# A change to a kernel

A Trainium2 kernel in Tile for eight cores. Each change is traced through the code before it is run; then its result is given, and at the end why.

## The inputs

The reference program's inputs, by name, type and shape, before any split over the cores:

~~~text
x: bfloat16 [64, 256, 128]
adj: bfloat16 [256, 256]
L0_gnn_w3_w: bfloat16 [128, 256]
L0_gnn_w3_b: bfloat16 [128]
L0_gnn_u3_w: bfloat16 [128, 128]
L0_gnn_u3_b: bfloat16 [128]
L0_gnn_w4_w: bfloat16 [128, 256]
L0_gnn_w4_b: bfloat16 [128]
L0_gnn_w5_w: bfloat16 [128, 256]
L0_gnn_w5_b: bfloat16 [128]
L0_gnn_u5_w: bfloat16 [128, 128]
L0_gnn_u5_b: bfloat16 [128]
L1_gnn_Theta1: bfloat16 [640, 128]
L1_gnn_bias: bfloat16 [128]
L2_gnn_weight: bfloat16 [128, 128]
L2_gnn_bias: bfloat16 [128]
L3_gnn_b_lin: bfloat16 [256]
L3_gnn_a: bfloat16 [256]
~~~

## The kernel

This version passes the check below.

~~~python
import concourse.tile as tile
from concourse import mybir
AL = mybir.AluOpType
AF = mybir.ActivationFunctionType
BF = mybir.dt.bfloat16
F32 = mybir.dt.float32
I32 = mybir.dt.int32
AX = mybir.AxisListType
GROUPS = [[0],[1],[2],[3],[4,5],[6,7]]
class Buf:
    def __init__(self, kind, owner=None):
        self.kind, self.owner = kind, owner
        self.slot = self.t = None
        self.writers, self.readers, self.open = [], [], False
class Op:
    def __init__(self, eng, cost, fn, reads, writes, prio, after=()):
        self.eng, self.cost, self.fn, self.prio, self.mode = eng, cost, fn, prio, "full"
        self.bufs = list(dict.fromkeys(list(reads) + list(writes)))
        deps = list(after)
        for b in reads:
            deps += b.writers
        for b in writes:
            deps += b.writers + b.readers
        for b in reads:
            b.readers.append(self)
        for b in writes:
            b.writers.append(self)
        self.deps = list(dict.fromkeys(d for d in deps if d is not self))
        self.end = None
        self.group = int(prio) - 10 if 10.0 <= prio < 20.0 else None
class Ext:
    eng = "ext"
    def __init__(self, end):
        self.end = end
SLACK = 0.1
LAT = {"ext": 0.0, "PE": 0.2, "ACT": 0.17, "DVE": 0.16, "Pool": 0.17, "DMA": 1.1}
class Sched:
    def __init__(self):
        self.slots, self.free = {}, {}
        self.t = dict.fromkeys(["PE", "ACT", "DVE", "Pool", "DMA"], 0.0)
        self.pending, self.order, self.held = [], [], {}
        self.sources = []
        self.started = False
        self.crit = 10.0
        self.chain_slots, self.chaining = [], False
        self.mode = "full"
    def op(self, eng, cost, fn, reads=(), writes=(), prio=10.0, after=()):
        o = Op(eng, cost, fn, reads, writes, prio, after)
        self.pending.append(o)
        return o
    def can_alloc(self, b):
        n = len(self.free[b.kind])
        if b.kind == "P" and b.owner is not None:
            lead = b.owner == min((o.group for o in self.pending if o.group is not None), default=None)
            return n >= ((1 if lead else 2) if self.held.get(b.owner) else (2 if lead else 4))
        return n >= 1
    def ready(self, o):
        r = 0.0
        for d in o.deps:
            if d.end is None:
                return None
            r = max(r, d.end + (0.0 if d.eng == o.eng != "Pool" else LAT[d.eng] + (SLACK if self.started else 0.0)))
        for b in o.bufs:
            if b.slot is None:
                if not self.can_alloc(b):
                    return None
                r = max(r, min(self.free[b.kind])[0])
        return r
    def place(self, o, eng, start):
        for b in o.bufs:
            if b.slot is None:
                fr = self.free[b.kind]
                pick = min(fr)
                fr.remove(pick)
                b.slot = pick[1]
                b.t = self.slots[b.kind][b.slot]
                if b.kind == "P":
                    self.held[b.owner] = self.held.get(b.owner, 0) + 1
        cost = o.cost[eng] if isinstance(o.cost, dict) else o.cost
        if eng == "PE":
            if o.mode != self.mode:
                cost += 0.11
            self.mode = o.mode
        o.eng, o.end = eng, start + cost
        self.t[eng] = o.end
        self.order.append(o)
        if o in self.pending:
            self.pending.remove(o)
        for b in o.bufs:
            self.maybe_release(b)
    def maybe_release(self, b):
        users = b.writers + b.readers
        if b.slot is None or b.open or any(u.end is None for u in users) or getattr(b, "done", False):
            return
        b.done = True
        when = max(u.end + LAT[u.eng] for u in users)
        if self.chaining and b.kind == "P" and b.slot >= 4:
            self.chain_slots.append(when)
        else:
            self.free[b.kind].append((when, b.slot))
        if b.kind == "P":
            self.held[b.owner] -= 1
    def run(self):
        while True:
            best = None
            for o in self.pending:
                r = self.ready(o)
                if r is None:
                    continue
                if isinstance(o.eng, tuple):
                    engs = o.eng[:1] if self.started else o.eng
                else:
                    engs = (o.eng,)
                eng = min(engs, key=lambda e: max(r, self.t[e]) + (o.cost[e] if isinstance(o.cost, dict) else o.cost))
                s = max(r, self.t[eng])
                pr = o.prio
                if eng == "PE" and o.group is not None and self.started:
                    pr = 3.0 + 0.1 * o.group
                key = (round(s, 3), pr)
                if best is None or key < best[0]:
                    best = (key, o, eng, s)
            for src in self.sources:
                got = src(self)
                if got is not None:
                    s, eng, make = got
                    key = (round(s, 3), 4.0 if eng == "PE" else 1000.0)
                    if best is None or key < best[0]:
                        best = (key, make, eng, s)
            if best is None:
                break
            key, o, eng, s = best
            if not self.started and isinstance(o, Op) and o.prio != self.crit:
                c = o.cost[eng] if isinstance(o.cost, dict) else o.cost
                for q in self.pending:
                    if q.prio == self.crit and (q.eng == eng or (isinstance(q.eng, tuple) and q.eng[0] == eng)):
                        r = self.ready(q)
                        if r is not None and r < s + c:
                            o, s = q, max(r, self.t[eng])
                            break
            if not isinstance(o, Op):
                o = o()
            self.place(o, eng, s)
        assert not self.pending, [(o.eng, o.prio) for o in self.pending[:10]]
    def emit(self):
        for o in self.order:
            if o.fn is not None:
                o.fn(o.eng)
def ca(n, ptr=0, src=61):
    return (src + n) / 1200 + 0.093 * ptr
def cd(n):
    return (66 + n) / 960
def cm(n):
    return n / 1950
def input_shard_spec():
    return {"x": (("core_a", "core_b", "hbm"), None, None)}
def kernel(tc, ins, outs):
    nc = tc.nc
    out = outs[0]
    NB = 8
    group_of = {b: (g, i) for g, bs in enumerate(GROUPS) for i, b in enumerate(bs)}
    S = Sched()
    with (
        tc.sbuf_pool(name="const", bufs=1) as cp,
        tc.sbuf_pool(name="state", bufs=1) as sp,
        tc.psum_pool(name="pp", bufs=1) as pp,
    ):
        for kind, n, cols, dt in [("R", 9, 4096, BF), ("A", 5, 2048, BF), ("T", 30, 512, BF), ("D", 2, 1024, BF), ("U", 4, 512, F32), ("C", 16, 8, F32), ("O", 8, 256, BF)]:
            S.slots[kind] = [sp.tile([128, cols], dt, name=f"{kind}{i}") for i in range(n)]
            S.free[kind] = [(0.0, i) for i in range(n)]
        S.slots["P"] = [pp.tile([128, 512], F32, name=f"bank{i}") for i in range(8)]
        chain = S.slots["P"][4:]
        S.free["P"] = [(0.0, i) for i in range(8)]
        every = [sp.tile([128, 8, 2, 128], BF, name=f"every{b}") for b in range(NB)]
        xv = ins["x"][:, :, :].rearrange("b (k p) d -> p b k d", p=128)
        arrive, n_load = {}, 0
        def load(key, dst, src, dur=0.2):
            nonlocal n_load
            nc.sync.dma_start(out=dst, in_=src)
            arrive[key] = Ext(max(2.3, 2.3 + 0.37 * n_load + dur))
            n_load += 1
        xN = [sp.tile([128, len(bs), 2, 128], BF, name=f"xN{g}") for g, bs in enumerate(GROUPS)]
        adjN = cp.tile([128, 2, 256], BF, name="adjN")
        adjE = cp.tile([128, 2, 256], BF, name="adjE")
        wraw = cp.tile([128, 8, 128], BF, name="wraw")
        bias_raw = cp.tile([128, 11], BF, name="bias_raw")
        theta = cp.tile([128, 5, 128], BF, name="theta")
        w2l = cp.tile([128, 128], BF, name="w2l")
        b2row = cp.tile([128, 128], BF, name="b2row")
        blrow = cp.tile([128, 256], BF, name="blrow")
        def load_x(g):
            load(f"x{g}", xN[g][:], xv[:, GROUPS[g][0]:GROUPS[g][-1] + 1])
        def load_w(nm):
            src = ins[f"L0_gnn_{nm}_w"][:, :]
            if nm[0] == "w":
                i = int(nm[1]) - 3
                load(nm, wraw[:, 2 * i:2 * i + 2, :], src.rearrange("o (s d) -> o s d", s=2))
            else:
                load(nm, wraw[:, 6 if nm == "u3" else 7, :], src)
        def load_b(i, nm):
            load(nm, bias_raw[:, i:i + 1], ins[nm][:].rearrange("(p o) -> p o", o=1))
        def row(ap, n):
            return ap.rearrange("(o d) -> o d", o=1).broadcast_to([128, n])
        load_x(0)
        load("adjN", adjN[:], ins["adj"][:, :].rearrange("(t p) w -> p t w", p=128))
        for nm in ["w4", "u3", "w3", "w5", "u5"]:
            load_w(nm)
        for i, nm in enumerate(["L0_gnn_w3_b", "L0_gnn_u3_b", "L0_gnn_w4_b", "L0_gnn_w5_b", "L0_gnn_u5_b"]):
            load_b(i, nm)
        for g in range(1, len(GROUPS)):
            load_x(g)
        load("theta", theta[:], ins["L1_gnn_Theta1"][:, :].rearrange("(s f) o -> f s o", f=128))
        load_b(5, "L1_gnn_bias")
        load_b(6, "L2_gnn_bias")
        load("w2l", w2l[:], ins["L2_gnn_weight"][:, :])
        load("b2row", b2row[:], row(ins["L2_gnn_bias"][:], 128))
        load("bl", bias_raw[:, 7:9], ins["L3_gnn_b_lin"][:].rearrange("(h p) -> p h", p=128))
        load("a", bias_raw[:, 9:11], ins["L3_gnn_a"][:].rearrange("(h p) -> p h", p=128))
        load("adjE", adjE[:], ins["adj"][:, :].rearrange("(p k) w -> p k w", k=2))
        load("blrow", blrow[:], row(ins["L3_gnn_b_lin"][:], 256))
        ident = cp.tile([128, 128], BF, name="ident")
        cent = cp.tile([128, 128], BF, name="cent")
        id125 = cp.tile([128, 128], BF, name="id125")
        idhalf = cp.tile([128, 128], BF, name="idhalf")
        meanm = cp.tile([128, 128], BF, name="meanm")
        onesm = cp.tile([128, 128], BF, name="onesm")
        halfm = cp.tile([128, 128], BF, name="halfm")
        mhalf = cp.tile([128, 4], F32, name="mhalf")
        def diag(t, base, fill):
            nc.gpsimd.memset(t[:], base)
            nc.gpsimd.affine_select(out=t[:], in_=t[:], compare_op=AL.not_equal, fill=fill,
                                    base=0, pattern=[[-1, 128]], channel_multiplier=1)
        diag(ident, 0.0, 1.0)
        diag(cent, -1.0 / 128, 1.0 - 1.0 / 128)
        nc.vector.memset(meanm[:], 1.0 / 128)
        nc.vector.memset(mhalf[:], -0.5)
        diag(idhalf, 0.0, 0.5)
        nidhalf = cp.tile([128, 128], BF, name="nidhalf")
        diag(nidhalf, 0.0, -0.5)
        diag(id125, 0.0, 1.25)
        nc.gpsimd.memset(onesm[:], 1.0)
        nc.gpsimd.memset(halfm[:], 0.5)
        SEL = cp.tile([128, 16, 2], BF, name="SEL")
        DEL = cp.tile([128, 16, 2], BF, name="DEL")
        NEG = cp.tile([128, 1, 2], BF, name="NEG")
        for r in range(4):
            nc.gpsimd.tensor_copy(SEL[32 * r:32 * r + 32].rearrange("p m k -> p (m k)"), ident[32 * r:32 * r + 32, 32 * r:32 * r + 32])
        nc.gpsimd.tensor_copy(DEL[:, 0:1], SEL[:, 0:1])
        nc.gpsimd.tensor_tensor(DEL[:, 1:16], SEL[:, 1:16], SEL[:, 0:15], AL.subtract)
        nc.gpsimd.tensor_scalar(NEG[:], SEL[:, 15:16], -1.0, None, AL.mult)
        bias = cp.tile([128, 11], F32, name="bias")
        bz = cp.tile([128, 3], F32, name="bz")
        nbl = cp.tile([128, 2], F32, name="nbl")
        b1 = bias[:, 5:6]
        b2 = bias[:, 6:7]
        Z = cp.tile([128, 2, 63], BF, name="Z")
        nc.gpsimd.memset(Z[:], 0.0)
        L = cp.tile([128, 2, 128], BF, name="L")
        nc.gpsimd.memset(L[:], 0.25)
        adjT = cp.tile([128, 2, 256], BF, name="adjT")
        wT = cp.tile([128, 5, 128], BF, name="wT")
        th = cp.tile([128, 3, 128], BF, name="th")
        tht = cp.tile([128, 128], F32, name="tht")
        consts = Ext(3.0)
        arr = lambda *k: [consts] + [arrive[x] for x in k]
        ready = {}
        def f_adjT(p):
            for s in range(2):
                for t in range(2):
                    nc.tensor.matmul(p.t[:, t * 256 + s * 128:t * 256 + (s + 1) * 128], adjN[:, s, t * 128:(t + 1) * 128], ident[:], start=True, stop=True, skip_group_check=True)
        def setup_adjT():
            p = Buf("P")
            S.op("PE", cm(512), lambda e: f_adjT(p), [], [p], 9.0, arr("adjN"))
            ready["adjT"] = [S.op("DVE", cd(512), lambda e: nc.vector.tensor_copy(adjT[:].rearrange("p t n -> p (t n)"), p.t[:]), [p], [], 9.0)]
        def setup_w(key, dst, parts):
            p = Buf("P")
            def fn(e):
                for i, (srcs, idm) in enumerate(parts):
                    for j, x in enumerate(srcs):
                        nc.tensor.matmul(p.t[:, i * 128:(i + 1) * 128], wraw[:, x, :], idm[:], start=j == 0, stop=j == len(srcs) - 1, skip_group_check=True)
            n = len(parts) * 128
            S.op("PE", cm(2 * n), fn, [], [p], 10.05, arr(*key))
            o = S.op("DVE", cd(n), lambda e: nc.vector.tensor_copy(dst, p.t[:, 0:n].rearrange("p (a b) -> p a b", b=128)), [p], [], 10.05)
            for k in key:
                ready[k] = [o]
        def f_bias0(e):
            nc.vector.tensor_copy(bias[:, 0:5], bias_raw[:, 0:5])
            nc.vector.tensor_tensor(bz[:, 0:1], bias[:, 0:1], bias[:, 1:2], AL.add)
            nc.vector.tensor_tensor(bz[:, 1:2], bias[:, 2:3], bias[:, 1:2], AL.add)
            nc.vector.tensor_tensor(bz[:, 2:3], bias[:, 3:4], bias[:, 4:5], AL.add)
            nc.vector.tensor_scalar(bz[:, 0:2], bz[:, 0:2], 0.5, None, AL.mult)
        def f_bias1(e):
            nc.vector.tensor_copy(bias[:, 5:11], bias_raw[:, 5:11])
            nc.vector.tensor_scalar(nbl[:], bias[:, 7:9], -1.0, None, AL.mult)
            for h in range(2):
                nc.vector.tensor_copy(Z[:, h, 31:32], bias_raw[:, 9 + h:10 + h])
                nc.vector.tensor_scalar(L[:, h, :], L[:, h, :], bias[:, 9 + h:10 + h], None, AL.mult)
        def f_th(e):
            nc.gpsimd.tensor_tensor(th[:, 1, :], theta[:, 1, :], theta[:, 3, :], AL.add)
            nc.gpsimd.tensor_tensor(tht[:], theta[:, 2, :], theta[:, 4, :], AL.add)
            nc.gpsimd.tensor_tensor(th[:, 0, :], theta[:, 0, :], tht[:], AL.subtract)
            nc.gpsimd.tensor_tensor(th[:, 2, :], tht[:], tht[:], AL.add)
        setup_adjT()
        setup_w(("w4", "u3"), wT[:, 1:4:2, :], [((2, 3), ident), ((6,), ident)])
        setup_w(("w3",), wT[:, 0:1, :], [((0, 1), ident)])
        setup_w(("w5", "u5"), wT[:, 2:5:2, :], [((4, 5), ident), ((7,), idhalf)])
        ready["bz"] = [S.op("DVE", 0.37, f_bias0, [], [], 10.05, arr("L0_gnn_w3_b", "L0_gnn_u3_b", "L0_gnn_w4_b", "L0_gnn_w5_b", "L0_gnn_u5_b"))]
        ready["bias"] = [S.op("DVE", 0.7, f_bias1, [], [], 10.06, arr("L1_gnn_bias", "L2_gnn_bias", "bl", "a"))]
        ready["th"] = [S.op("Pool", 1.55, f_th, [], [], 10.06, arr("theta"))]
        T_ = lambda: Buf("T")
        C_ = lambda: Buf("C")
        xF, h4T, h4N = {}, {}, {}
        def mmseq(ps, terms):
            for i, (lhsT, rhs) in enumerate(terms):
                nc.tensor.matmul(ps, lhsT, rhs, start=i == 0, stop=i == len(terms) - 1, skip_group_check=True)
        def front(g):
            GB = len(GROUPS[g])
            T, Q = GB * 256, GB * 2
            pr = 10.0 + g
            qs = [slice(q * 128, (q + 1) * 128) for q in range(Q)]
            P_ = lambda: Buf("P", owner=g)
            def nb(b, q):
                return b.t[:, q * 128:(q + 1) * 128]
            def pe(cols, fn, reads, dst, needs=()):
                S.op("PE", cm(cols), lambda e: fn(), reads, [dst], pr, [o for k in needs for o in ready.get(k) or [arrive[k]]])
            def gemm(terms, needs=()):
                p = P_()
                if g > 1:
                    pe(T * len(terms), lambda: mmseq(p.t[:, 0:T], [(w, x.t[:, 0:T]) for w, x in terms]), [x for _, x in terms], p, needs)
                    return p
                for i, (w, x) in enumerate(terms):
                    pe(T, lambda i=i, w=w, x=x: nc.tensor.matmul(p.t[:, 0:T], w, x.t[:, 0:T], start=i == 0, stop=i == len(terms) - 1, skip_group_check=True), [x], p, needs)
                return p
            def perq(terms, reads, p=None):
                p = p or P_()
                def fn():
                    for q in range(Q):
                        mmseq(p.t[:, qs[q]], [f(q) for f in terms])
                def one(i, f):
                    for q in range(Q):
                        lhsT, rhs = f(q)
                        nc.tensor.matmul(p.t[:, qs[q]], lhsT, rhs, start=i == 0 and q == 0, stop=i == len(terms) - 1, skip_group_check=True)
                if len(reads) == len(terms) and g <= 1:
                    for i, f in enumerate(terms):
                        pe(T, lambda i=i, f=f: one(i, f), [reads[i]], p)
                else:
                    pe(T * len(terms), fn, reads, p)
                return p
            def evac(p, dst=None, fast=True):
                dst = dst or T_()
                def fn(e):
                    (nc.scalar.copy if e == "ACT" else nc.vector.tensor_copy)(dst.t[:, 0:T], p.t[:, 0:T])
                S.op(("ACT", "DVE"), {"ACT": ca(T), "DVE": cd(T)}, fn, [p], [dst], pr)
                return dst
            def act(p, func, bias=None, scale=1.0, needs=()):
                dst = T_()
                kw = {} if bias is None else {"bias": bias}
                S.op("ACT", ca(T, bias is not None), lambda e: nc.scalar.activation(dst.t[:, 0:T], p.t[:, 0:T], func, scale=scale, **kw), [p], [dst], pr, [o for k in needs for o in ready[k]])
                return dst
            def tt(a, b, op, pool=False):
                dst = T_()
                eng = "Pool" if pool else "DVE"
                S.op(eng, 0.08 + T / 600 if pool else cd(T / 2), lambda e: (nc.gpsimd if pool else nc.vector).tensor_tensor(dst.t[:, 0:T], a.t[:, 0:T], b.t[:, 0:T], op), [a, b], [dst], pr)
                return dst
            def rsqrt(sq, col, fl, op, vp):
                def fn():
                    for q in range(Q):
                        nc.tensor.matmul(vp.t[:, q:q + 1], sq.t[:, qs[q]], col, start=True, stop=True, skip_group_check=True)
                pe(60 * Q, fn, [sq], vp)
                v, rs = C_(), C_()
                S.op("DVE", 0.075, lambda e: nc.vector.tensor_scalar(v.t[:, 0:Q], vp.t[:, 0:Q], fl, None, op), [vp], [v], pr)
                S.op("Pool", 0.32 + 0.165 * Q, lambda e: nc.gpsimd.tensor_tensor(rs.t[:, 0:Q], v.t[:, 0:Q], mhalf[:, 0:Q], AL.pow), [v], [rs], pr)
                return rs
            def q3(ap):
                return ap.rearrange("p (q d) -> p q d", d=128)
            def scaled(x, rs, func):
                dst = T_()
                if g == 0:
                    op0, v = (AL.max, 0.0) if func == AF.Relu else (AL.mult, 1.0)
                    S.op("DVE", cd(T), lambda e: nc.vector.scalar_tensor_tensor(
                        q3(dst.t[:, 0:T]), q3(x.t[:, 0:T]), v, rs.t[:, 0:Q].unsqueeze(2).broadcast_to([128, Q, 128]), op0, AL.mult), [x, rs], [dst], pr)
                for q in range(Q if g else 0):
                    S.op("ACT", ca(128, 1), lambda e, q=q: nc.scalar.activation(nb(dst, q), x.t[:, qs[q]], func, scale=rs.t[:, q:q + 1]), [x, rs], [dst], pr)
                return dst
            def layernorm(xs):
                xc = gemm([(cent[:], x) for x in xs])
                sq = act(xc, AF.Square)
                xn = perq([lambda q, x=x: (x.t[:, qs[q]], cent[:]) for x in xs], xs)
                rs = rsqrt(sq, meanm[:, 0:1], 1e-5, AL.add, xc)
                dn = scaled(xn, rs, AF.Relu)
                p = perq([lambda q: (nb(dn, q), ident[:])], [dn])
                return evac(p), dn
            def agg(hN, A):
                p = P_()
                def fn():
                    for b in range(GB):
                        mmseq(p.t[:, b * 256:(b + 1) * 256], [(nb(hN, 2 * b + t), A[:, t, :]) for t in range(2)])
                pe(2 * T, fn, [hN], p, ["adjT"])
                return p
            p = P_()
            def xt():
                for q in range(Q):
                    nc.tensor.matmul(p.t[:, qs[q]], xN[g][:, q // 2, q % 2, :], ident[:], start=True, stop=True, skip_group_check=True)
            pe(T, xt, [], p, [f"x{g}"])
            xT = evac(p)
            hT, hN = layernorm([xT])
            for step in range(5):
                mT = evac(agg(hN, adjT))
                r = act(gemm([(wT[:, 3, :], hT), (wT[:, 1, :], mT)], ["w4"]), AF.Tanh, bz[:, 1:2], 0.5, ["bz"])
                z = act(gemm([(wT[:, 3, :], hT), (wT[:, 0, :], mT)], ["w3"]), AF.Tanh, bz[:, 0:1], 0.5)
                rh = tt(r, hT, AL.mult)
                hv = act(gemm([(wT[:, 2, :], mT), (wT[:, 4, :], hT), (wT[:, 4, :], rh)], ["w5"]), AF.Tanh, bz[:, 2:3])
                if g > 99:
                    parts = [hT, hv, tt(tt(hv, hT, AL.subtract), z, AL.mult)]
                    if step < 4:
                        hT = evac(gemm([(idhalf[:], x) for x in parts]))
                        hN = evac(perq([lambda q, x=hT: (nb(x, q), ident[:])], [hT]))
                    else:
                        xT = evac(gemm([(ident[:], xT)] + [(idhalf[:], x) for x in parts]))
                    continue
                zh = tt(z, hT, AL.mult, pool=g > 0)
                zv = tt(z, hv, AL.mult)
                parts = [(hT, idhalf), (zh, nidhalf), (hv, idhalf), (zv, idhalf)]
                if step < 4:
                    hN = evac(perq([lambda q, x=x, i=i: (x.t[:, qs[q]], i[:]) for x, i in parts], [x for x, _ in parts]))
                    hT = evac(gemm([(i[:], x) for x, i in parts]))
                else:
                    xT = evac(gemm([(ident[:], xT)] + [(i[:], x) for x, i in parts]))
            h, hn = layernorm([xT])
            m = agg(hn, adjN)
            m2 = P_()
            def nat_agg(hn=hn):
                for b in range(GB):
                    for k in range(2):
                        mmseq(m2.t[:, (2 * b + k) * 128:(2 * b + k + 1) * 128],
                              [(adjN[:, t, k * 128:(k + 1) * 128], nb(hn, 2 * b + t)) for t in range(2)])
            pe(2 * T, nat_agg, [hn], m2)
            x1n = evac(m2)
            x1 = evac(m)
            x2 = evac(agg(x1n, adjN))
            o1 = act(gemm([(th[:, 0, :], h), (th[:, 1, :], x1), (th[:, 2, :], x2)], ["th"]), AF.Relu, b1, needs=["bias"])
            h, hn = layernorm([xT, o1])
            y = evac(agg(hn, adjT))
            ps = gemm([(w2l[:], h), (w2l[:], y)], ["w2l", "b2row", "adjE", "blrow"])
            sq = act(ps, AF.Square, b2)
            yn = perq([lambda q: (meanm[:], b2row[:]), lambda q: (nb(h, q), w2l[:]), lambda q: (nb(y, q), w2l[:])], [h, y])
            rs = rsqrt(sq, onesm[:, 0:1], 1e-24, AL.max, ps)
            yb = scaled(yn, rs, AF.Identity)
            px = perq([lambda q, x=xT: (ident[:], nb(x, q)), lambda q: (ident[:], nb(o1, q)), lambda q: (nb(yb, q), ident[:])], [xT, o1, yb])
            xF[g] = evac(px)
            h4T[g], h4N[g] = layernorm([xF[g]])
            for b_ in (xF[g], h4T[g], h4N[g]):
                b_.open = True
        class Batch:
            def __init__(self, b):
                self.b, self.left, self.units, self.prepped, self.closed = b, 64, [], False, False
                self.g, self.bl = group_of[b]
                self.m_of, self.n_red = {}, 0
            def prep(self):
                g, bl = self.g, self.bl
                pr = 1.0 + self.b * 0.1
                ups, sp_ = Buf("P"), Buf("P")
                self.sp = sp_
                hT = h4T[g]
                def lin(dst, t):
                    hb = hT.t[:, bl * 256:(bl + 1) * 256]
                    for h in range(2):
                        nc.tensor.matmul(dst.t[:, h * 256:(h + 1) * 256], adjT[:, t, h * 128:(h + 1) * 128], hb, start=True, stop=True, skip_group_check=True)
                S.op("PE", cm(512), lambda e: lin(ups, 0), [hT], [ups], pr)
                S.op("PE", cm(512), lambda e: lin(sp_, 1), [hT], [sp_], pr)
                self.nu, self.sd, self.uN = Buf("T"), Buf("D"), Buf("T" if self.chain else "U")
                self.keep = (self.nu, self.sd, self.uN) + (() if self.chain else (sp_,))
                def uv(h):
                    return ups.t[:, h * 256:(h + 1) * 256].rearrange("p (g m k) -> p g m k", k=2, g=4)
                def f_nu(h, sign):
                    lo, hi = (0, 2 * self.split[h][0]) if sign > 0 else (2 * self.split[h][0], 32 - self.split[h][2])
                    if hi > lo:
                        nv = self.nuv(h).rearrange("p m g k -> p g m k")
                        nc.scalar.activation(nv[:, :, lo:hi], uv(h)[:, :, lo:hi], AF.Identity,
                                             bias=(bias[:, 7 + h:8 + h] if sign > 0 else nbl[:, h:h + 1]), scale=float(sign))
                def f_uf(h):
                    lo = 32 - self.split[h][2]
                    if lo < 32:
                        nc.scalar.activation(self.ufv(h)[:, :, lo:32], uv(h)[:, :, lo:32], AF.Identity, bias=bias[:, 7 + h:8 + h])
                for h in range(2):
                    S.op("ACT", 0.24, lambda e, h=h: f_nu(h, 1), [ups], [self.nu], pr)
                    S.op("ACT", 0.24, lambda e, h=h: f_nu(h, -1), [ups], [self.nu], pr)
                    S.op("ACT", ca(512), lambda e, h=h: nc.scalar.copy(
                        self.sdv(h), sp_.t[:, h * 256:(h + 1) * 256].unsqueeze(2).broadcast_to([128, 256, 2])), [sp_], [self.sd], pr)
                if self.chain:
                    up = Buf("P")
                    def f_un(e):
                        for t in range(2):
                            nc.tensor.matmul(up.t[:, t * 256:(t + 1) * 256], hT.t[:, bl * 256 + t * 128:bl * 256 + (t + 1) * 128], adjT[:, 0, :], start=True, stop=False, skip_group_check=True)
                            nc.tensor.matmul(up.t[:, t * 256:(t + 1) * 256], meanm[:], blrow[:], start=False, stop=True, skip_group_check=True)
                    S.op("PE", cm(1024), f_un, [hT], [up], pr)
                    S.op("ACT", ca(512), lambda e: nc.scalar.copy(self.uN.t[:], up.t[:]), [up], [self.uN], pr)
                else:
                    for h in range(2):
                        S.op("ACT", 0.2, lambda e, h=h: f_uf(h), [ups], [self.uN], pr)
                for x in self.keep:
                    x.open = True
                self.E = Buf("P")
                self.E.open = True
                def einit():
                    Ef = self.E.t[:]
                    nc.tensor.matmul(Ef, id125[:], adjE[:].rearrange("p k j -> p j k"), start=True, stop=False, skip_group_check=True)
                    for h in range(2):
                        nc.tensor.matmul(Ef, L[:, h, :], self.sd.t[:, h * 512:(h + 1) * 512], start=False, stop=False, skip_group_check=True)
                S.op("PE", cm(1536), lambda e: einit(), [self.sd], [self.E], pr)
                self.prepped = True
            def nuv(self, h):
                return self.nu.t[:, h * 256:(h + 1) * 256].rearrange("p (m g k) -> p m g k", m=32, g=4)
            def ufv(self, h):
                return self.uN.t[:, h * 256:(h + 1) * 256].rearrange("p (g m k) -> p g m k", m=32, g=4)
            def sdv(self, h):
                return self.sd.t[:, h * 512:(h + 1) * 512].rearrange("p (j k) -> p j k", k=2)
            def reduce(self, h, m, R):
                self.n_red += 1
                for gg in range(4):
                    nc.tensor.matmul(self.E.t[32 * gg:32 * gg + 32, :], Z[:, h, 31 - m:63 - m], R[gg],
                                     start=False, stop=self.n_red == 64, skip_group_check=True, tile_position=(0, 32 * gg))
            def take(self, kind, n):
                u = (kind, len([k for k, _ in self.units if k == kind]))
                self.units.append(u)
                self.left -= n
                if self.left == 0:
                    for x in self.keep:
                        x.open = False
                        closing.append(x)
                    self.assign()
                    self.post()
                return u
            def assign(self):
                n = {k: len([1 for q, _ in self.units if q == k]) for k in ("dma", "dve", "act")}
                na = n["act"] // 2
                _, d, a = min((abs(2 * d - n["dma"]) + abs(2 * a - na), d, a) for d in range(n["dma"] + 1) for a in range(na + 1)
                              if 0 <= 16 - d - a <= n["dve"])
                self.split = [(d, 16 - d - a, 2 * a), (n["dma"] - d, n["dve"] - (16 - d - a), n["act"] - 2 * a)]
                pos = {"dma": [], "dve": [], "act": []}
                for h in range(2):
                    D, V, A = self.split[h]
                    pos["dma"].append([(h, 2 * i) for i in range(D)])
                    pos["dve"].append([(h, 2 * D + 2 * i) for i in range(V)])
                    pos["act"].append([(h, 2 * D + 2 * V + i) for i in range(A)])
                for k, (p0, p1) in pos.items():
                    for i, hm in enumerate(p0 + p1):
                        self.m_of[(k, i)] = hm
            def red2(self, u, R):
                for mm_ in range(2):
                    def fn(e, mm_=mm_):
                        h, m = self.m_of[u]
                        self.reduce(h, m + mm_, [R.t[:, (mm_ * 4 + gg) * 512:(mm_ * 4 + gg + 1) * 512] for gg in range(4)])
                    o = S.op("PE", 0.26, fn, [R], [], 5.0, after=self.E.writers[:1])
                    o.mode = "col"
                    o.bufs.append(self.E)
                    self.E.writers.append(o)
            def dma_unit(self):
                R = Buf("R")
                R.open = True
                u = ("dma", len([k for k, _ in self.units if k == "dma"]))
                def f_copy(e):
                    h, m = self.m_of[u]
                    nc.gpsimd.tensor_copy(R.t[:].bitcast(I32).rearrange("p (a j) -> p a j", a=8),
                                          self.nuv(h)[:, m:m + 2].rearrange("p m g k -> p (m g k)").bitcast(I32).unsqueeze(2).broadcast_to([128, 8, 256]))
                def f_dma(e):
                    h, m = self.m_of[u]
                    nc.gpsimd.dma_start(out=R.t[:].rearrange("p (a x) -> p a x", a=8),
                                        in_=self.sd.t[:, h * 512:(h + 1) * 512].unsqueeze(1).broadcast_to([128, 8, 512]), accum_op=AL.add)
                first = S.op("Pool", 1.83, f_copy, [self.nu], [R], 900.0)
                S.pending.remove(first)
                S.op("Pool", 0.9, f_dma, [], [R], 20.0)
                S.op("DMA", 2.91, None, [self.sd], [R], 20.0)
                rl = S.op("DVE", 1.14, lambda e: nc.vector.tensor_scalar(R.t[:], R.t[:], 0.0, None, AL.max), [], [R], 20.0)
                self.red2(u, R)
                R.open = False
                inflight.append(rl)
                self.take("dma", 2)
                return first
            def dve_unit(self):
                R = Buf("R")
                R.open = True
                u = ("dve", len([k for k, _ in self.units if k == "dve"]))
                def f(e):
                    h, m = self.m_of[u]
                    nc.vector.tensor_tensor(R.t[:].rearrange("p (a j k) -> p a j k", a=8, k=2), self.sdv(h).unsqueeze(1).broadcast_to([128, 8, 256, 2]),
                                            self.nuv(h)[:, m:m + 2].rearrange("p m g k -> p (m g) k").unsqueeze(2).broadcast_to([128, 8, 256, 2]), AL.max)
                first = S.op("DVE", 2.2, f, [self.nu, self.sd], [R], 900.0)
                S.pending.remove(first)
                self.red2(u, R)
                R.open = False
                self.take("dve", 2)
                return first
            def ptr_unit(self):
                R = Buf("A")
                R.open = True
                u = ("act", len([k for k, _ in self.units if k == "act"]))
                def f(gg, k):
                    h, m = self.m_of[u]
                    nc.scalar.activation(R.t[:].rearrange("p (g j k) -> p g j k", g=4, k=2)[:, gg, :, k], self.sp.t[:, h * 256:(h + 1) * 256],
                                         AF.Relu, bias=self.ufv(h)[:, gg, m, k:k + 1])
                ops = [S.op("ACT", 0.36, lambda e, gg=gg, k=k: f(gg, k), [self.sp, self.uN], [R], 30.0) for gg in range(4) for k in range(2)]
                def fr(e):
                    h, m = self.m_of[u]
                    self.reduce(h, m, [R.t[:, gg * 512:(gg + 1) * 512] for gg in range(4)])
                o = S.op("PE", 0.26, fr, [R], [], 5.0, after=self.E.writers[:1])
                o.mode = "col"
                o.bufs.append(self.E)
                self.E.writers.append(o)
                R.open = False
                act_live.append(ops[-1])
                self.take("act", 1)
                S.pending.remove(ops[0])
                return ops[0]
            def act_unit(self):
                R = Buf("A")
                R.open = True
                u = ("act", len([k for k, _ in self.units if k == "act"]))
                g_, bl = self.g, self.bl
                hT = h4T[g_]
                def f_chain(half):
                    h, m = self.m_of[u]
                    prev = self.m_of.get(("act", u[1] - 1))
                    for x in range(2):
                        gg = 2 * half + x
                        ps = chain[gg][:]
                        steps = []
                        if prev is None or prev[0] != h:
                            nc.tensor.matmul(ps, adjT[:, 1, h * 128:(h + 1) * 128], hT.t[:, bl * 256:(bl + 1) * 256].unsqueeze(2).broadcast_to([128, 256, 2]),
                                             start=True, stop=False, skip_group_check=True)
                            steps.append((SEL, m))
                        elif m == 16:
                            steps += [(NEG, 15), (SEL, 16)]
                        else:
                            steps.append((DEL, m))
                        for W, mm_ in steps:
                            r0 = 64 * (gg % 2) + 32 * (mm_ // 16)
                            sel = W[r0:r0 + 32, 0 if W is NEG else mm_ % 16]
                            nc.tensor.matmul(ps, self.uN.t[r0:r0 + 32, (gg // 2) * 256 + h * 128:(gg // 2) * 256 + (h + 1) * 128],
                                             sel.unsqueeze(1).broadcast_to([32, 256, 2]), start=False, stop=True, skip_group_check=True, tile_position=(r0, 0))
                first = None
                for half in range(2):
                    C = chain_buf[half]
                    o = S.op("PE", 0.26 + 0.6 * (u[1] == 0), lambda e, half=half: f_chain(half), [self.uN, hT], [C], 4.0)
                    o.mode = "row"
                    if first is None:
                        first = o
                    C.writers, C.readers = [o], []
                    for gg in (2 * half, 2 * half + 1):
                        a_ = S.op("ACT", 0.478, lambda e, gg=gg: nc.scalar.activation(
                            R.t[:, gg * 512:(gg + 1) * 512], chain[gg][:], AF.Relu), [C], [R], 30.0)
                def fr(e):
                    h, m = self.m_of[u]
                    self.reduce(h, m, [R.t[:, gg * 512:(gg + 1) * 512] for gg in range(4)])
                o = S.op("PE", 0.26, fr, [R], [], 5.0, after=self.E.writers[:1])
                o.mode = "col"
                o.bufs.append(self.E)
                self.E.writers.append(o)
                R.open = False
                act_live.append(a_)
                self.take("act", 1)
                S.pending.remove(first)
                return first
            def post(self):
                b, g, bl, E = self.b, self.g, self.bl, self.E
                pr = 0.0
                mx, nmx, sm, rc = C_(), C_(), C_(), C_()
                Ev = lambda: E.t[:].rearrange("p (j k) -> p j k", k=2)
                k2 = lambda ap: ap.rearrange("p (k x) -> p k x", k=2)
                S.op("DVE", 0.6, lambda e: nc.vector.tensor_reduce(mx.t[:, 0:2], E.t[:].rearrange("p (j k) -> p k j", k=2), AX.X, AL.max), [E], [mx], pr)
                S.op("DVE", 0.075, lambda e: nc.vector.tensor_scalar(nmx.t[:, 0:2], mx.t[:, 0:2], -0.8, None, AL.mult), [mx], [nmx], pr)
                P = Buf("T")
                for k in range(2):
                    S.op("ACT", 0.45, lambda e, k=k: nc.scalar.activation(
                        P.t[:, k * 256:(k + 1) * 256], Ev()[:, :, k], AF.Exp, bias=nmx.t[:, k:k + 1], scale=0.8, accum_out=sm.t[:, k:k + 1]), [E, nmx], [P, sm], pr)
                S.op("DVE", 0.08, lambda e: nc.vector.reciprocal(rc.t[:, 0:2], sm.t[:, 0:2]), [sm], [rc], pr)
                E.open = False
                ptp, opx, PT = Buf("P"), Buf("P"), Buf("T")
                def f_pt(e):
                    for jb in range(2):
                        for k in range(2):
                            nc.tensor.matmul(ptp.t[:, (2 * jb + k) * 128:(2 * jb + k + 1) * 128], P.t[:, k * 256 + jb * 128:k * 256 + (jb + 1) * 128], idhalf[:],
                                             start=True, stop=True, skip_group_check=True)
                S.op("PE", cm(512), f_pt, [P], [ptp], pr)
                S.op("ACT", ca(512), lambda e: nc.scalar.copy(PT.t[:], ptp.t[:]), [ptp], [PT], pr)
                def f_o(e):
                    for k in range(2):
                        mmseq(opx.t[:, 256 + k * 128:256 + (k + 1) * 128], [
                            (xF[g].t[:, bl * 256:(bl + 1) * 256].rearrange("p (n k) -> p k n", k=2)[:, k], ident[:]), (meanm[:], halfm[:])])
                        mmseq(opx.t[:, k * 128:(k + 1) * 128], [
                            (PT.t[:, (2 * jb + k) * 128:(2 * jb + k + 1) * 128], h4N[g].t[:, (2 * bl + jb) * 128:(2 * bl + jb + 1) * 128]) for jb in range(2)])
                S.op("PE", cm(1024), f_o, [PT, xF[g], h4N[g], h4T[g]], [opx], pr)
                if bl == len(GROUPS[g]) - 1:
                    for x in (xF[g], h4N[g], h4T[g]):
                        x.open = False
                tn, O = Buf("U"), Buf("O")
                for k in range(2):
                    S.op("ACT", 0.25, lambda e, k=k: nc.scalar.activation(
                        tn.t[:, k * 128:(k + 1) * 128], opx.t[:, k * 128:(k + 1) * 128], AF.Tanh, scale=rc.t[:, k:k + 1]), [opx, rc], [tn], pr)
                S.op("DVE", 0.34, lambda e: nc.vector.scalar_tensor_tensor(O.t[:], tn.t[:, 0:256], 0.5, opx.t[:, 256:512], AL.mult, AL.add), [tn, opx], [O], pr)
                def f_send(e):
                    Ov = k2(O.t[:])
                    cc.remote_dma_broadcast_einops(every[b][:], Ov, remote_sem=cc.sems[b], repeat="R p k d -> S p R k d")
                    cc.wait_inc(cc.sems[b], 16, acquire=[every[b][:]])
                    ov = out[:, :, :].rearrange("(r b) (p k) d -> b p r (k d)", b=NB, k=2)
                    nc.sync.dma_start(out=ov[b], in_=every[b][:].rearrange("p r k d -> p r (k d)"))
                send = S.op("Pool", 0.3, f_send, [O], [], pr)
                S.op("DMA", 1.5, None, [], [], pr, after=[send])
                S.op("DMA", 1.5, None, [], [], pr, after=[send])
        batches = [Batch(b) for b in range(NB)]
        inflight, closing, act_live = [], [], []
        chain_buf = [Buf("chain") for _ in range(2)]
        for i, c in enumerate(chain_buf):
            c.slot, c.t, c.open = i, chain[i], True
        for g in range(len(GROUPS)):
            front(g)
        def current(least=0):
            for B in batches:
                if B.left > least:
                    return B
            return None
        def next_prep(S):
            B = next((B for B in batches if not B.prepped), None)
            if B is None:
                return
            if B.b and (not batches[B.b - 1].prepped or batches[B.b - 1].left > 32):
                return
            if any(w.end is None for w in h4T[B.g].writers + h4N[B.g].writers):
                return
            S.started = True
            if not S.chaining and len(set(o.group for o in S.pending if o.group is not None)) <= 1:
                S.chaining = True
                S.chain_slots = [t for t, i in S.free["P"] if i >= 4]
                S.free["P"] = [f for f in S.free["P"] if f[1] < 4]
            B.chain = S.chaining
            B.prep()
        def unit_source(eng):
            def src(S):
                while closing:
                    S.maybe_release(closing.pop())
                next_prep(S)
                B = current(14 if eng == "Pool" else 0)
                if B is None or not B.prepped or any(w.end is None for x in (B.nu, B.sd, B.uN) for w in x.writers) :
                    return None
                if eng == "ACT":
                    if B.chain or not S.free["A"] or any(o.end is None for o in act_live) or last_act(B):
                        return None
                    return max([S.t[eng], min(S.free["A"])[0]] + [w.end + 0.25 for x in (B.sp, B.uN) for w in x.writers]), eng, B.ptr_unit
                if eng == "PE":
                    if not B.chain:
                        return None
                    if len(S.chain_slots) < 4:
                        return None
                    if not S.free["A"] or len([o for o in act_live if o.end is None]) >= 2 or (last_act(B)):
                        return None
                    C = chain_buf[0]
                    r = [o.end for o in C.writers + C.readers]
                    if any(x is None for x in r):
                        return None
                    t = max([S.t["PE"], max(S.chain_slots)] + [x + 0.2 for x in r] + [w.end + 0.25 for x in (B.nu, B.sd, B.uN) for w in x.writers] + [min(S.free["A"])[0]])
                    return t, "PE", B.act_unit
                if not S.free["R"]:
                    return None
                t = max(S.t[eng], max(w.end for x in (B.nu, B.sd, B.uN) for w in x.writers) + 0.25,
                        min(S.free["R"])[0])
                last = B.b == NB - 1
                if eng == "DVE":
                    return (t, eng, B.dve_unit) if B.left >= 2 else None
                if B.left < 2:
                    return None
                live = [o for o in inflight if o.end is None]
                if len(live) >= 4 or len(S.free["R"]) < 2:
                    return None
                return t, eng, B.dma_unit
            return src
        def last_act(B):
            odd = len([1 for k, _ in B.units if k == "act"]) % 2
            return B.left < (1 if odd else 2)
        S.sources = [unit_source(e) for e in ("DVE", "ACT", "PE", "Pool")]
        S.batches = batches
        S.run()
        ET = mybir.EngineType
        with tc.collective(replica_groups=[list(range(8))], shared_outs=[e[:] for e in every], sems=8) as cc:
            with tc.manual_schedule(engines={ET.PE, ET.Activation, ET.DVE, ET.Pool}):
                S.emit()
~~~

## The check

Each version is built for the chip and then run in the instruction-level simulator with its race detector on. The run must end, and the outputs must be finite and agree with the reference within bounds. A version can fail by a data race, a semaphore race, a deadlock, NaN or inf, wrong values, a read of memory that it has not written, or a refusal by the build. The simulator fills memory that was never written with NaN and refuses most reads of bytes that still belong to an earlier tile. Tile gives a tile its slot at its first write; tiles of one tag take their slots in the order in which the code first writes them, while other ready work may be reordered; a deadlock over slots is found when the kernel is built.

## Change 1, to the kernel above

~~~diff
--- before.py
+++ after.py
@@ -533,7 +533,7 @@
             def assign(self):
                 n = {k: len([1 for q, _ in self.units if q == k]) for k in ("dma", "dve", "act")}
                 na = n["act"] // 2
-                _, d, a = min((abs(2 * d - n["dma"]) + abs(2 * a - na), d, a) for d in range(n["dma"] + 1) for a in range(na + 1)
+                _, d, a = min((abs(2 * d - n["dma"]) + (8 * (na - a) if self.chain else abs(2 * a - na)), d, a) for d in range(n["dma"] + 1) for a in range(na + 1)
                               if 0 <= 16 - d - a <= n["dve"])
                 self.split = [(d, 16 - d - a, 2 * a), (n["dma"] - d, n["dve"] - (16 - d - a), n["act"] - 2 * a)]
                 pos = {"dma": [], "dve": [], "act": []}
@@ -620,27 +620,23 @@
                 def f_chain(half):
                     h, m = self.m_of[u]
                     prev = self.m_of.get(("act", u[1] - 1))
-                    for x in range(2):
-                        gg = 2 * half + x
-                        ps = chain[gg][:]
-                        steps = []
-                        if prev is None or prev[0] != h:
-                            nc.tensor.matmul(ps, adjT[:, 1, h * 128:(h + 1) * 128], hT.t[:, bl * 256:(bl + 1) * 256].unsqueeze(2).broadcast_to([128, 256, 2]),
+                    begin = prev is None or prev[0] != h
+                    banks = (2 * half, 2 * half + 1)
+                    if begin:
+                        for gg in banks:
+                            nc.tensor.matmul(chain[gg][:], adjT[:, 1, h * 128:(h + 1) * 128], hT.t[:, bl * 256:(bl + 1) * 256].unsqueeze(2).broadcast_to([128, 256, 2]),
                                              start=True, stop=False, skip_group_check=True)
-                            steps.append((SEL, m))
-                        elif m == 16:
-                            steps += [(NEG, 15), (SEL, 16)]
-                        else:
-                            steps.append((DEL, m))
-                        for W, mm_ in steps:
+                    steps = [(SEL, m)] if begin else [(NEG, 15), (SEL, 16)] if m == 16 else [(DEL, m)]
+                    for W, mm_ in steps:
+                        for gg in banks:
                             r0 = 64 * (gg % 2) + 32 * (mm_ // 16)
                             sel = W[r0:r0 + 32, 0 if W is NEG else mm_ % 16]
-                            nc.tensor.matmul(ps, self.uN.t[r0:r0 + 32, (gg // 2) * 256 + h * 128:(gg // 2) * 256 + (h + 1) * 128],
+                            nc.tensor.matmul(chain[gg][:], self.uN.t[r0:r0 + 32, (gg // 2) * 256 + h * 128:(gg // 2) * 256 + (h + 1) * 128],
                                              sel.unsqueeze(1).broadcast_to([32, 256, 2]), start=False, stop=True, skip_group_check=True, tile_position=(r0, 0))
                 first = None
                 for half in range(2):
                     C = chain_buf[half]
-                    o = S.op("PE", 0.26 + 0.6 * (u[1] == 0), lambda e, half=half: f_chain(half), [self.uN, hT], [C], 4.0)
+                    o = S.op("PE", 0.26 + 0.65 * (u[1] == 0), lambda e, half=half: f_chain(half), [self.uN, hT], [C], 4.0)
                     o.mode = "row"
                     if first is None:
                         first = o
~~~

### Trace

1. The diff, hunk by hunk.
   - `assign`: the cost minimised over `(d, a)` gets a chain-only term, `8 * (na - a)` in place of `abs(2 * a - na)`. It touches `self.split` and `m_of`, and so the ranges of `nu` written by `f_nu` and the `m` of every unit.
   - `f_chain`: the loop over two banks moves inside the loop over steps. Both opening matmuls come first, then each step for both banks. It touches banks `chain[0..3]` (physical 4 to 7), and reads `adjT`, `hT`, `uN`, `SEL`, `DEL`, `NEG`.
   - Cost literal 0.6 becomes 0.65 in `S.op("PE", ...)` for `u[1] == 0`. It touches only the modelled times.

2. Is the minimisation still over a non-empty set with non-negative splits? `take` counts 2 for dma and dve and 1 for act, from 64, so the act count is even at close and `n_dma + n_dve + na = 32`. Take 12 dma, 11 dve, 18 act: na = 9. The weight 8 forces a = 9. Then d = 6 gives 16-6-9 = 1, within 0..11. The split is (6, 1, 18) and (6, 10, 0). Half 0 has 12+2+18 = 32 rows and half 1 has 12+20+0 = 32. The filter line `if 0 <= 16 - d - a <= n["dve"]` is unchanged, so feasibility is what it was. With na = 0 both terms vanish for the act part.

3. Do `nu` writers still cover the readers? For half 0, the positive range is 0..12 and the negative 12..14 (`32 - self.split[h][2]` = 14). Dma units read m = 0,2,..,10 and the dve unit reads m = 12. For half 1 the ranges are 0..12 and 12..32, with dma at 0..10 and dve at 12..30. Rows 14..31 of half 0 in `nu` stay unwritten, but only act units hold those `m`, and `f_chain` reads `uN`, which `f_un` and its copy fill whole. If A were 32, the guard `if hi > lo` skips an empty activation. The closures run in `S.emit()`, after `assign` has filled `split`. No unwritten read follows.

4. Is the chain itself right over a longer run? Old split for the same counts: |2a - 9| is least at a = 4, so half 0 had 8 rows from m = 24 and half 1 had 10 from m = 22. Neither met `m == 16` after a start. The new one starts at m = 14 and runs to 31.
   - First trip, u 0: `begin` true. Bank 4 gets `adjT.T @ hT` with start, then bank 5. Then step `(SEL, 14)`: gg 0 has r0 = 0, gg 1 has r0 = 64. Half 1 does banks 6 and 7 with columns 256.. of `uN`.
   - u 1, m = 15: `DEL[15]` = SEL[15] - SEL[14], replacing u14 with u15.
   - u 2, m = 16: NEG at r0 = 32*(15//16) = 0, then SEL index 0 at r0 = 32. This removes u15 and adds u16.
   - u 3, m = 17: `DEL[1]` = SEL[1] - SEL[0] at r0 = 32.
   - Last, m = 31: `DEL[15]` at r0 = 32.
   
   `SEL` column pair (m, k) picks partition 2m+k of each 32-row block, matching node order 64gg + 2m + k in `uN`. The telescoped sums are right.

5. Are NEG's operands legal and written? `NEG` is [128,1,2], written by Pool from `SEL[:, 15:16]`. `W[r0:r0+32, 0 if W is NEG ...]` gives [32,2], broadcast to [32,256,2]: 512 columns, one bank. Stationary is [32,128] at the same r0, so `tile_position=(r0, 0)` matches the start partitions 0, 32, 64, 96. All legal.

6. Does interleaving disturb `has_written`? By the Trainium skill's PSUM page a `first_mm` clears bits over the bank it writes only. The opening of bank 5 cannot clear bank 4, so the later step on bank 4 still adds. Each bank keeps its own opening before its own step, in queue order.

7. Can two row tiles now meet in one bank? For an ordinary step, gg even and gg odd use row tiles 0 and 64 (or 32 and 96) but different banks, which the pages allow. The opening uses all 128 rows, so its row groups overlap the following step's. At m = 16 the order is NEG bank 4 row 0, NEG bank 5 row 64, SEL bank 4 row 32, SEL bank 5 row 96. Bank 4 is written from row tiles 0 and 32 with only one other matmul between. The Trainium skill (PSUM) says different row tiles may not access one bank at the same time and software must order them. No printed line puts a wait there. The old body issued the same pair directly adjacent, so the new order spaces them further, but the new split makes the path likelier to be reached. The TensorE page says matmuls start and complete in program order, with starts about 4 ns apart in different row groups, so overlap on silicon stays possible. Between m = 16 and m = 17, the ACT reads of each bank order unit against unit. Whether the race detector treats two same-engine matmuls as ordered is not shown; this stays the open risk.

8. Is any cross-engine ordering lost? The op still reads `uN`, `hT` and writes `chain_buf[half]`. The two relus of a half read `chain[gg]` after it and precede the next unit's op on that half, whose readiness needs `C.readers` ended. Real waits come from accesses to each bank tile, and the access set per emission is unchanged. Opening bank 5 before stepping bank 4 only waits for an earlier read of that bank, already emitted; no cycle arises.

9. Does the act placement disturb `E`? `reduce` fires once per (h, m); the split covers all 64, and `n_red == 64` still sets stop on the last. `Z[:, h, 31 - m:63 - m]` stays in 0..63. Dve rows omit a per-row term, which softmax over j removes, so moving rows between methods is harmless.

10. Is rounding a concern? A chain of 17 differences in fp32, with products by ±1 of bf16 values, drifts by fp32 roundings only, far below the bf16 written to `R`.

11. The 0.65 literal shifts modelled starts by 0.05 and may change unit counts. `can_alloc`, `chain_slots` and the tile dependencies still govern, so another mix meets step 2 again.

12. Weighing: splits, indices and ordering close. The riskiest access is the `(NEG, 15), (SEL, 16)` pair into one bank from two row tiles; its values close by the in-order TensorE completion, while a bank conflict there is only possible. A pass is the likelier forecast, with a reported bank conflict next.

Verdict before the run: it passes the check (chance of passing: 77 in 100).

### Result

The version failed with a data race.

~~~text
concourse.bass_interp.WorkerRaceCondition: Worker process crashed during simulation: 1 (exit code 1), 2 (exit code 1), 3 (exit code 1), 4 (exit code 1), 5 (exit code 1), 6 (exit code 1), 7 (exit code 1), 8 (exit code 1)
Worker 1 raised bass_rust.PsumBankConflict: PSUM bank conflict (core 0): PE WRITE(bank4_181) and the earlier PE WRITE(bank4_181) both use PSUM bank 4, partitions 0-31, and nothing orders them: the earlier instruction is PE instruction #5932 and engine PE is only synchronized with PE instructions through #5886. PSUM collision: two Tensor Engine matmuls from different row tiles (stationary operands at SBUF partitions 0 and 32, tiling mode 32x128) write the same PSUM bank quadrant (partitions 0-127 and 0-127) without ordering. The PE array runs different row tiles of one tiling mode concurrently; [cut]
Prior Instruction I-4633 :  PE Matmult wait:S[Activation_88]>=822 out=[dt.float32@bank4_181_set:[[512, 128], [1, 512]]] in=[dt.bfloat16@NEG_268_set:[[2, 32], [0, 256], [1, 2]], dt.bfloat16@T10_127_set:[[512, 32], [1, 128]]] start_tensor_calc=False stop_tensor_calc=True tile_size=(32, 128) tile_position=(0, 0) ldweights=False  layer=timed_kernel
Current Instruction I-4635 :  PE Matmult out=[dt.float32@bank4_181_set:[[512, 128], [1, 512]]] in=[dt.bfloat16@SEL_266_set+1024:[[32, 32], [0, 256], [1, 2]], dt.bfloat16@T10_127_set+16384:[[512, 32], [1, 128]]] start_tensor_calc=False stop_tensor_calc=True tile_size=(32, 128) tile_position=(32, 0) ldweights=False  update:S[PE_88]+=3 layer=timed_kernel
Prior Instruction Traceback:
File "kernel.py", line 780, in kernel
S.emit()
File "kernel.py", line 147, in emit
o.fn(o.eng)
File "kernel.py", line 639, in <lambda>
o = S.op("PE", 0.26 + 0.65 * (u[1] == 0), lambda e, half=half: f_chain(half), [self.uN, hT],
~~~

## Trying a fix

Step 7 found this fault. The message's I-4633 is `(NEG, 15)` at `tile_position=(0, 0)`, I-4635 is `(SEL, 16)` at `(32, 0)`, both writing `bank4_181`; PE is synchronized only through #5886, before #5932. The repair leaves one 32-row tile per bank between ACT reads.

~~~diff
--- before.py
+++ after.py
@@ -621,5 +621,5 @@
                     h, m = self.m_of[u]
                     prev = self.m_of.get(("act", u[1] - 1))
-                    begin = prev is None or prev[0] != h
+                    begin = prev is None or prev[0] != h or m == 16
                     banks = (2 * half, 2 * half + 1)
                     if begin:
@@ -627,5 +627,5 @@
                             nc.tensor.matmul(chain[gg][:], adjT[:, 1, h * 128:(h + 1) * 128], hT.t[:, bl * 256:(bl + 1) * 256].unsqueeze(2).broadcast_to([128, 256, 2]),
                                              start=True, stop=False, skip_group_check=True)
-                    steps = [(SEL, m)] if begin else [(NEG, 15), (SEL, 16)] if m == 16 else [(DEL, m)]
+                    steps = [(SEL, m)] if begin else [(DEL, m)]
                     for W, mm_ in steps:
                         for gg in banks:
~~~

At m = 16 each bank is reopened with `start=True` over all 128 rows, then takes only `(SEL, 16)` at r0 = 32 or 96. The same opening-then-step pair ran at this chain's start without a report. The relus of m = 15 order the old row tile before the opening. `hT` is already among the op's reads, and the values equal the telescoped ones. The new risk is a later fault of the skewed split, such as another ordering conflict. Chance of passing: 90 in 100.

The patched version passed the check.

The run confirms that the reported bank conflict is gone and no second fault shows; the patched version was not run on a chip. The patch cures the fault: each bank gets a full-array opening and then one row tile. It gives up the incremental update at `m == 16` for a fresh opening, and keeps the rest of the change. `NEG` and `0 if W is NEG` are now dead and could go.

## Why change 1 failed

The rule is in the message and in the Trainium skill (PSUM): different row tiles may not write one bank quadrant at once, and software must order them. What protected the `m == 16` line before was most likely the balanced split, since a half needs more than 16 act rows to meet it past a chain's start. A chip could hit it too: the page measured error 1004 at four or more fp32 columns; these write 512.

The trace in hindsight. Step 12 went wrong. Step 7 found the very pair, cited the rule and left the pair as an open risk. It wrote "Whether the race detector treats two same-engine matmuls as ordered is not shown", and step 12 held that "its values close by the in-order TensorE completion". In-order start and completion does not keep two matmuls apart: the page used in step 7 puts starts in different row groups about 4 ns apart, while each streams 512 columns. Step 7's "No printed line puts a wait there" already met the stated condition for a collision.

Step 4 had the deciding arithmetic: its example moves the act rows from 8 and 10 to 18 in half 0, starting at m = 14 and so passing 16. The path is met in the trace's own example, yet step 7 called it only "likelier to be reached".

The splits in steps 2 to 4 recount correctly. Step 6 on the opening and step 8 on the waits between units hold too, and the patched version relies on both when it reopens the bank at m = 16. Those waits never covered two steps inside one unit.

To carry over. When a change to a split or a run length lets a loop cross a row-tile boundary, list the row tile of each matmul that writes one PSUM bank quadrant between two waits. Two different row tiles of one tiling mode there, with no wait between, can collide on the chip, and queue order alone does not prevent it.
